# A change to a kernel

A Trainium2 kernel in raw Bass for eight cores. Each change is traced through the code before it is run; then its result is given, and at the end why.

## The inputs

From the reference program:

~~~python
kernel_name = 'mk_recurrent_d1_jaxref_r8_241f96'
_drawn_inputs = setup_inputs
def setup_inputs(seed: int=0):
    np.random.seed(seed)
    _w = jnp.asarray
    def _L0_attn_setup():
        import jax, jax.numpy as jnp
        import numpy as np
        H = 512
        D = H // 4
        key = jax.random.key(seed)
        k1, k2, k3, k4, k5 = jax.random.split(key, 5)
        x = jax.random.normal(k1, (4, 512, H), dtype=jnp.float32)
        s_in = 1.0 / np.sqrt(H)
        Wqkv = jax.random.normal(k2, (H, 3 * D), dtype=jnp.float32) * s_in
        bqkv = jax.random.normal(k3, (3 * D,), dtype=jnp.float32) * 0.01
        Wo = jax.random.normal(k4, (D, H), dtype=jnp.float32) * (1.0 / np.sqrt(D))
        bo = jax.random.normal(k5, (H,), dtype=jnp.float32) * 0.01
        return {'x': x, 'Wqkv': Wqkv, 'bqkv': bqkv, 'Wo': Wo, 'bo': bo}
    _L0_attn_in = _L0_attn_setup()
    def _L0_ffn_setup():
        import jax, jax.numpy as jnp
        import numpy as np
        H = 512
        I = 1792
        G = 128
        def dequant(q, s, g=G):
            O, In = q.shape
            return (q.reshape(O, In // g, g).astype(s.dtype) * s[:, :, None]).reshape(O, In)
        key = jax.random.key(seed)
        ks = jax.random.split(key, 7)
        x = jax.random.normal(ks[0], (2, 256, H), dtype=jnp.float32)
        def mk_qlinear(kq, ksc, out_d, in_d):
            q = jax.random.randint(kq, (out_d, in_d), -8, 8, dtype=jnp.int32)
            s = jax.random.uniform(ksc, (out_d, in_d // G), dtype=jnp.float32, minval=0.005, maxval=0.02)
            return (q, s)
        gate_q, gate_s = mk_qlinear(ks[1], ks[2], I, H)
        up_q, up_s = mk_qlinear(ks[3], ks[4], I, H)
        down_q, down_s = mk_qlinear(ks[5], ks[6], H, I)
        return {'x': x, 'gate_q': gate_q, 'gate_s': gate_s, 'up_q': up_q, 'up_s': up_s, 'down_q': down_q, 'down_s': down_s}
    _L0_ffn_in = _L0_ffn_setup()
    _d = {'L0_attn_x': _L0_attn_in['x'], 'L0_attn_Wqkv': _L0_attn_in['Wqkv'], 'L0_attn_bqkv': _L0_attn_in['bqkv'], 'L0_attn_Wo': _L0_attn_in['Wo'], 'L0_attn_bo': _L0_attn_in['bo'], 'L0_ffn_gate_q': _L0_ffn_in['gate_q'], 'L0_ffn_gate_s': _L0_ffn_in['gate_s'], 'L0_ffn_up_q': _L0_ffn_in['up_q'], 'L0_ffn_up_s': _L0_ffn_in['up_s'], 'L0_ffn_down_q': _L0_ffn_in['down_q'], 'L0_ffn_down_s': _L0_ffn_in['down_s']}
    _x0 = _d['L0_attn_x']
    _d['L0_attn_x'] = jax.random.normal(jax.random.fold_in(jax.random.key(seed), 1), (1, 2048, 512), dtype=_x0.dtype)
    del _x0
    return _d
def setup_inputs(seed=0):
    import zlib
    import numpy as np
    out = dict(_drawn_inputs(seed))
    spreads = {}
    factors = {'L0_attn_bo': 2.688}
    for name, (base, spread) in spreads.items():
        noise = np.random.default_rng([zlib.crc32(name.encode()), seed]).standard_normal(out[name].shape)
        drawn = base * np.exp(spread * noise) if base else spread * noise
        out[name] = jnp.asarray(drawn.astype(out[name].dtype))
    for name, factor in factors.items():
        out[name] = (out[name] * factor).astype(out[name].dtype)
    return out
~~~

## The kernel

This version passes the check below. Parts that the changes do not touch are left out, as marked.

~~~python
from contextlib import ExitStack
import concourse.bass as bass
from concourse import mybir
F32 = mybir.dt.float32
F16 = mybir.dt.float16
BF16 = mybir.dt.bfloat16
I32 = mybir.dt.int32
ALU = mybir.AluOpType
ACT = mybir.ActivationFunctionType
AX_X = mybir.AxisListType.X
AX_XY = mybir.AxisListType.XY
CORES = 8
P = 128
ROWS = 2048
OWN = ROWS // CORES
HID = 512
D = HID // 4
INNER = 1792
LN_EPS = 1e-5
HT = HID // P
OT = INNER // P
# ... lines 22 to 27 stand in the diff
POOL_NORMALISES = tuple(t for t in range(ROWS // P) if t not in ACT_NORMALISES)
KP = RT // 2
PAIRS = OT // 2
GATE_AT = 0
UP_AT = GATE_AT + OT * HT
DOWN_AT = UP_AT + OT * HT
BO_AT = DOWN_AT + HT * OT
# ... lines 35 to 44 left out
INVERSE_BITS = float((127 + 127) << 23)
# ... lines 46 to 48 left out
S_RING = 5
PV_LAG = 4
H_RING = 3
Y_RING = 4
G_RING = 3
F_RING = 5
WARM = 80
def ffn_items():
    def gate_up(u):
        return [(kind, 2 * u + b, g) for b in range(2) for g in range(HT) for kind in "gu"]
    def down(tile):
        return [("y", tile, j) for j in range(HT)]
    steps = []
    for u in range(PAIRS):
        gu = gate_up(u)
        if u == 0:
            steps.append(gu)
        elif u == 1:
            steps.append(gu + down(0) + down(1))
        elif u == 2:
            steps.append(gu)
        else:
            ys = down(2 * u - 4) + down(2 * u - 3)
            if u < PAIRS - 1:
                steps.append([item for n in range(HT) for item in gu[4 * n:4 * n + 4] + ys[2 * n:2 * n + 2]])
# ... lines 74 to 82 stand in the diff
POOL_Y = 8
FIRST_Y = 4
EARLY = FIRST_Y * HT
POOL_ADDS = (0, 1, 2, 4, 5)
AHEAD = EARLY + HT
MAIN = 2
# ... lines 89 to 95 stand in the diff
    return kind != "y" and tile in POOL_ADDS and at == HT - 1
def both_added(tile):
# ... lines 98 to 104 stand in the diff
        gate_up16 = sb("gate_up16", [P, 2 * HT, INNER], F16)
        gate16, up16 = gate_up16[:, 0:HT], gate_up16[:, HT:2 * HT]
        down16 = sb("down16", [P, OT, HID], F16)
        cols = sb("cols", [P, COLUMNS], F32)
        gate_col = cols[:, GATE_AT:UP_AT].rearrange("p (o g) -> p o g", g=HT)
        up_col = cols[:, UP_AT:DOWN_AT].rearrange("p (o g) -> p o g", g=HT)
        down_col = cols[:, DOWN_AT:BO_AT].rearrange("p (j t) -> p j t", t=OT)
        bo_col = cols[:, BO_AT:BQKV_AT]
        bqkv_col = cols[:, BQKV_AT:COLUMNS]
        gate_dq = sb("gate_dq", [P, OT, HT], F32)
        up_dq = sb("up_dq", [P, OT, HT], F32)
        down_dq = sb("down_dq", [P, HT, OT], F32)
        wqkv32 = sb("wqkv32", [P, HT, 3 * D], F32)
        wqkv16 = sb("wqkv16", [P, 2, HT, 3 * D], F16)
        wo32 = sb("wo32", [P, HID], F32)
        wo16 = sb("wo16", [P, 2, HID], F16)
        bqkv_sc = sb("bqkv_sc", [P, 3], F32)
        ident = sb("ident", [P, P], F32)
        ones16 = sb("ones16", [P, P], F16)
        shift_up = sb("shift_up", [P, P], BF16)
        absmax = sb("absmax", [P, 5], F32)
        absmax_all = sb("absmax_all", [P, 4], F32)
        ones_rows = sb("ones_rows", [4, P], F32)
# ... lines 128 to 136 stand in the diff
        attn_unscale = sb("attn_unscale", [P, 1], F32)
        act_warm = sb("act_warm", [P, 1], F32)
        xnT = sb("xnT", [P, 2, HT, ROWS], F16)
        bn6 = sb("bn6", [P, RT, 6], F32)
# ... lines 141 to 146 left out
        attnT = sb("attnT", [P, HT, OWN], F32)
        ysum = sb("ysum", [P, HT, OWN], F32)
        x_res = sb("x_res", [P, HT, OWN], F32)
        q32 = sb("q32", [P, OWN], F32)
        k32 = sb("k32", [P, 2, BANK], F32)
        q16 = sb("q16", [P, 2, OWN], F16)
        k16 = sb("k16", [P, 2, ROWS], F16)
        v16 = sb("v16", [P, 2, RT, D + 1], F16)
# ... lines 155 to 157 left out
        neg_max = sb("neg_max", [P, OWN], F16)
        p16 = sb("p16", [P, P_RING, 2, 2, OWN], F16)
        inv_sum = sb("inv_sum", [P, QT], F32)
        o_norm = sb("o_norm", [P, QT, D], F32)
        o16 = sb("o16", [P, 2, OWN], F16)
        with ExitStack() as rows_scope:
            x_rows = sb("x_rows", [P, RT, HID], F32, rows_scope)
        g32 = sb("g32", [P, G_RING, 2, OWN], F32)
        u32 = sb("u32", [P, G_RING, 2, OWN], F32)
        silu32 = sb("silu32", [P, 2, OWN], F32)
        h32 = sb("h32", [P, 2, 2, OWN], F32)
        h16 = sb("h16", [P, H_RING, 2, 2, OWN], F16)
        y_part = sb("y_part", [P, Y_RING, HT, OWN], F32)
        bank = [ctx.enter_context(nc.psum_tensor(f"bank{b}", [P, BANK], F32)) for b in range(8)]
# ... lines 172 to 174 left out
        ffn_ps, silu_ps = (bank[3], bank[4], bank[0], bank[1], bank[2]), bank[5]
        names = """weights_landed wo_landed scales_landed residual_landed gate_up_landed gate_up_rest_landed
            down_landed out_stored ident_zeroed ident_ready ones_ready v_ones_ready consts_ready absmax_ready absmax_turned row_max_ready row_diag_ready absmax_spread wo_absmax_ready wo_absmax_turned wo_max_ready wo_absmax_spread fit_ready wo_fit_ready w_scaled w_hi_ready wk_ready wqv_ready
            wo_hi_ready wo_ready qkv_scales_ready scales_ready stats_ready moments_ready var_ready mul_ready half_ready
            rstd_ready xn_ready xn_act_ready xn_transposed xn_hi_ready xn_lo_ready q_product
            k_product v_product q32_ready k32_ready q_hi_ready q_lo_ready
# ... lines 181 to 187 stand in the diff
        x_landed = [ctx.enter_context(nc.semaphore(f"x_landed_{c}")) for c in range(NG)]
        def drained(item):
            if drained_by_vector(item):
                return s["dve_drained"], DVE_ITEMS.index(item) + 1
            return s["act_drained"], ACT_ITEMS.index(item) + 1
        def produced(item):
            return s["ffn_product"], FFN_ITEMS.index(item) // 2 + 1
        def ffn_out(item):
            pair, half = divmod(FFN_ITEMS.index(item), 2)
            held = ffn_ps[(pair - AHEAD) % F_RING]
# ... lines 198 to 205 stand in the diff
            return score_ps[kp % S_RING].rearrange("p (k q) -> p k q", q=OWN)
        def xT_at(t):
            return (0, 1, 7)[t % 3] if t < GROUPS[3][0] else t % 2
        def xT_ps(t):
            return bank[xT_at(t)].rearrange("p (i r) -> p i r", r=P)
        def early(pair):
            return FFN_ITEMS[2 * pair:2 * pair + 2]
        def tiles_of(c):
            return range(*GROUPS[c])
        def rows_of(c):
            return slice(GROUPS[c][0] * P, GROUPS[c][1] * P)
# ... lines 217 to 220 left out
        outv = outT.rearrange("(j p) r -> p j r", p=P)
        block = ctx.enter_context(nc.Block())
        @block.sync
        def _(sp):
            xv = x.rearrange("(t p) h -> p t h", p=P)
            for c in range(NG):
# ... lines 227 to 232 stand in the diff
                sp.dma_start(outv[:, j, :], x_res[:, j, :]).then_inc(s["out_stored"], 16)
            sp.wait_ge(s["out_stored"], 16 * HT)
        @block.gpsimd
        def _(pool):
# ... lines 237 to 247 left out
            nc.gpsimd.memset(ysum[:], 0.0).then_inc(s["ysum_zeroed"], 1)
            def normalise(t):
                pool.wait_ge(s["rstd_ready"], group_of(t) + 1)
                nc.gpsimd.tensor_scalar(x_rows[:, t, :], x_rows[:, t, :], x_mul[:, t:t + 1],
                                        x_add[:, t:t + 1], ALU.mult, ALU.add
                                        ).then_inc(s["xn_ready"], 1)
            def scale_w(m):
                part = slice(m * D, (m + 1) * D)
                pool.wait_ge(s["fit_ready"], 1)
                nc.gpsimd.tensor_scalar(wqkv32[:, :, part], wqkv32[:, :, part], fit[:, 0:1], 0.0,
                                        ALU.mult, ALU.add).then_inc(s["w_scaled"], 1)
            def w_lo(m, n):
                part = slice(m * D, (m + 1) * D)
                pool.wait_ge(s["w_scaled"], n - 1)
                pool.wait_ge(s["w_hi_ready"], n)
                nc.gpsimd.tensor_tensor(wqkv16[:, 1, :, part], wqkv32[:, :, part],
                                        wqkv16[:, 0, :, part], ALU.subtract).then_inc(s["wqv_ready"], 1)
            def split_q():
                pool.wait_ge(s["q32_ready"], 1)
                pool.wait_ge(s["q_hi_ready"], 1)
                nc.gpsimd.tensor_tensor(q16[:, 1, :], q32[:], q16[:, 0, :], ALU.subtract
                                        ).then_inc(s["q_lo_ready"], 1)
            def split_k(c):
                pool.wait_ge(s["k32_ready"], c + 1)
                pool.wait_ge(s["k_hi_ready"], c + 1)
                nc.gpsimd.tensor_tensor(k16[:, 1, rows_of(c)], k32[:, c % 2, 0:width(c)],
                                        k16[:, 0, rows_of(c)], ALU.subtract
                                        ).then_inc(s["k_lo_ready"], 1)
            def normalise_group(c):
                tiles = slice(*GROUPS[c])
# ... lines 278 to 283 left out
                nc.gpsimd.tensor_tensor(x_add[:, tiles], minus_mean[:, tiles], x_mul[:, tiles], ALU.mult
# ... lines 285 to 290 left out
            first, rest = slice(0, FIRST_Y * P), slice(FIRST_Y * P, INNER)
            def add_y(tile):
                js = [j for j in range(HT) if not drained_by_vector(("y", tile, j))]
                pool.wait_ge(*drained(("y", tile, js[-1])))
                if tile == 0:
                    pool.wait_ge(s["ysum_zeroed"], 1)
                else:
                    pool.wait_ge(s["y_added"], tile)
                nc.gpsimd.tensor_tensor(ysum[:, js[0]:], ysum[:, js[0]:],
                                        y_part[:, tile % Y_RING, js[0]:], ALU.add
                                        ).then_inc(s["y_added"], 1)
            def h_lo(u):
                pool.wait_ge(s["h_hi_ready"], u + 1)
                nc.gpsimd.tensor_tensor(h16[:, u % H_RING, 1], h32[:, u % 2], h16[:, u % H_RING, 0],
                                        ALU.subtract).then_inc(s["h_lo_ready"], 1)
            def add_gate_up(tile):
                for n, (kind, dst) in enumerate((("g", g32), ("u", u32))):
                    pool.wait_ge(*drained((kind, tile, HT - 1)))
                    pool.wait_ge(*drained((kind, tile, HT - 2)))
                    nc.gpsimd.tensor_tensor(dst[:, tile // 2 % G_RING, tile % 2, :],
# ... lines 311 to 316 stand in the diff
            load_weights(gate_up16[:, :, rest], gate_up_q[:, :, rest], "gate_up_rest_landed")
            scale_w(0)
            scale_w(2)
# ... lines 320 to 322 left out
            load_weights(down16[:], down_q, "down_landed")
            split_k(0)
            split_q()
            normalise_group(3)
# ... lines 327 to 332 stand in the diff
            add_gate_up(1)
            add_gate_up(2)
# ... lines 335 to 340 stand in the diff
                if u == MAIN:
                    add_gate_up(FIRST_Y)
                if u < PAIRS:
# ... lines 344 to 350 left out
            for n, j in enumerate(POOL_LAST):
                pool.wait_ge(s["final_silu"], j + 1)
                pool.wait_ge(s["attn_stored"], j + 1)
                nc.gpsimd.tensor_tensor(ysum[:, j, :], ysum[:, j, :], attnT[:, j, :], ALU.mult
                                        ).then_inc(s["final_pool_scaled"], 1)
                pool.wait_ge(s["final_pool_scaled"], n + 1)
                nc.gpsimd.tensor_tensor(x_res[:, j, :], ysum[:, j, :], x_res[:, j, :], ALU.add
                                        ).then_inc(s["final_pool_ready"], 1)
        @block.scalar
        def _(act):
            act.dma_start(wqkv32[:], wqkv.rearrange("(i p) f -> p i f", p=P)
                          ).then_inc(s["weights_landed"], 16)
            act.dma_start(cols[:], columns).then_inc(s["scales_landed"], 16)
            def xn_hi(t):
                act.wait_ge(s["xn_transposed"], t + 1)
                nc.scalar.activation(xnT[:, 0, :, t * P:(t + 1) * P],
                                     xT_ps(t), ACT.Copy
                                     ).then_inc(s["xn_hi_ready"], 1)
            def w_hi(m):
                part = slice(m * D, (m + 1) * D)
                if m == 1:
                    nc.scalar.activation(wqkv16[:, 0, :, part], wqkv32[:, :, part], ACT.Copy,
                                         scale=fit[:, 0:1]).then_inc(s["w_hi_ready"], 1)
                else:
                    act.wait_ge(s["w_scaled"], 1 if m == 0 else 2)
                    nc.scalar.activation(wqkv16[:, 0, :, part], wqkv32[:, :, part], ACT.Copy
# ... lines 377 to 405 left out
            def drain(item):
                kind, tile, at = item
                act.wait_ge(*produced(item))
                if kind == "y":
                    if tile >= Y_RING:
                        act.wait_ge(s["y_added"], tile - Y_RING + 1)
# ... lines 412 to 414 left out
                elif added_by_pool(item):
                    if tile >= Y_RING:
                        act.wait_ge(s["y_added"], tile - Y_RING + 1)
# ... lines 418 to 420 left out
                else:
                    if tile // 2 >= G_RING:
                        act.wait_ge(s["h_ready"], tile // 2 - G_RING + 1)
                    dst = (g32 if kind == "g" else u32)[:, tile // 2 % G_RING, tile % 2, :]
                    scale = (gate_dq if kind == "g" else up_dq)[:, tile, at:at + 1]
                nc.scalar.activation(dst, ffn_out(item), ACT.Copy, scale=scale
                                     ).then_inc(s["act_drained"], 1)
            def silu(u):
# ... lines 429 to 432 left out
                else:
                    act.wait_ge(*drained(("g", 2 * u + 1, HT - 1)))
                if u:
                    act.wait_ge(s["h_ready"], u)
                if u == 1:
                    act.wait_ge(*drained(early(AHEAD - 2)[1]))
                nc.scalar.activation(silu_of(u), g32[:, u % G_RING], ACT.Silu).then_inc(s["silu_done"], 1)
            def h_hi(u):
                act.wait_ge(s["h_ready"], u + 1)
                if u >= H_RING:
                    act.wait_ge(*produced(("y", 2 * (u - H_RING) + 1, HT - 1)))
# ... lines 444 to 491 left out
            for kp in range(KP):
# ... lines 493 to 501 left out
                if kp == 5:
                    act.wait_ge(s["wo_fit_ready"], 1)
                    nc.scalar.activation(wo16[:, 0, :], wo32[:], ACT.Copy, scale=fit[:, 3:4]
                                         ).then_inc(s["wo_hi_ready"], 1)
            drain_early(AHEAD - 2)
            drain_early(AHEAD - 1)
            def o_hi():
                act.wait_ge(s["o_transposed"], 1)
                nc.scalar.activation(o16[:, 0, :], tail_ps[:, 0:OWN], ACT.Identity,
                                     bias=bqkv_sc[:, 2:3]).then_inc(s["o_hi_ready"], 1)
            def store_attention(j):
                act.wait_ge(s["attn_product"], j + 1)
                src = (tail_ps, o_ps)[j // 2][:, (j % 2) * OWN:(j % 2 + 1) * OWN]
                nc.scalar.activation(attnT[:, j, :], src, ACT.Identity, scale=attn_unscale[:, 0:1],
                                     bias=bo_col[:, j:j + 1]).then_inc(s["attn_stored"], 1)
            u_last = PAIRS - 1
# ... lines 518 to 531 stand in the diff
                    if n == 2 and u < PAIRS:
                        silu(u - 1)
                    if n == 6 and u < PAIRS:
                        h_hi(u - 1)
                    if n == 8 and u == u_last:
                        last_silu(0)
                    if n == 2 and u == u_last + 1:
                        last_h_hi(1)
                    drain(item)
                if u == MAIN:
# ... lines 542 to 555 stand in the diff
            for n, j in enumerate(POOL_LAST):
                act.wait_ge(s["final_pool_ready"], n + 1)
                act.dma_start(outv[:, j, :], x_res[:, j, :]).then_inc(s["out_stored"], 16)
        @block.vector
        def _(dve):
            small = [0]
            def chain(op):
                small[0] += 1
                op.then_inc(s["dve_small"], 1)
                dve.wait_ge(s["dve_small"], small[0])
            def row_statistics(c, first=0, last=4):
                if first == 0:
                    dve.wait_ge(x_landed[c], 16)
                for t in tiles_of(c)[first:last]:
# ... lines 570 to 572 left out
            def moments(c):
                dve.wait_ge(s["stats_ready"], c + 1)
                for t in tiles_of(c):
                    last = nc.vector.bn_aggr(mean_var[:, t, :], bn6[:, t, :])
                last.then_inc(s["moments_ready"], 1)
                if c == 3:
                    split_v(0)
                tiles = slice(*GROUPS[c])
                dve.wait_ge(s["moments_ready"], c + 1)
                nc.vector.tensor_scalar(var_eps[:, tiles], mean_var[:, tiles, 1], X_SCALE ** -2,
                                        LN_EPS * X_SCALE ** -2, ALU.mult, ALU.add)
                nc.vector.tensor_scalar(minus_mean[:, tiles], mean_var[:, tiles, 0], -1.0, None, ALU.mult
# ... lines 585 to 588 left out
            def xn_lo(c, first=0, last=4):
                for t in tiles_of(c)[first:last]:
                    dve.wait_ge(s["xn_hi_ready"], t + 1)
                    nc.vector.tensor_tensor(xnT[:, 1, :, t * P:(t + 1) * P],
                                            xT_ps(t),
                                            xnT[:, 0, :, t * P:(t + 1) * P], ALU.subtract
                                            ).then_inc(s["xn_lo_ready"], 1)
            def split_v(c):
                dve.wait_ge(s["v_hi_ready"], c + 1)
                t0, t1 = GROUPS[c]
                nc.vector.scalar_tensor_tensor(v16[:, 1, t0:t1, 0:D],
                                               v_ps[:, 0:width(c)].rearrange("p (t d) -> p t d", d=D),
                                               qkv_unscale[:, 0:1], v16[:, 0, t0:t1, 0:D],
                                               ALU.mult, ALU.subtract).then_inc(s["v_lo_ready"], 1)
            def wk_lo():
                part = slice(D, 2 * D)
# ... lines 605 to 608 left out
            def reduce_scores(c):
                for qt in range(QT):
                    item = c * QT + qt
                    dve.wait_ge(s["max_product"], item + 1)
                    nc.vector.reduce_max(max_parts[:, qt, c:c + 1], max_ps[item % 2][:, 0:width(c)], AX_X
                                         ).then_inc(s["max_reduced"], 1)
            def accumulate(item):
                kind, tile, at = item
                dve.wait_ge(*produced(item))
                if kind == "y":
                    scale = down_dq[:, at, tile:tile + 1]
                    dst = ysum[:, at, :]
                    if drained_by_vector(("y", tile - 1, at)):
                        dve.wait_ge(*drained(("y", tile - 1, at)))
                    else:
                        dve.wait_ge(s["y_added"], tile)
                else:
                    dve.wait_ge(*drained((kind, tile, at - 1)))
                    dst = (g32 if kind == "g" else u32)[:, tile // 2 % G_RING, tile % 2, :]
                    scale = (gate_dq if kind == "g" else up_dq)[:, tile, at:at + 1]
                nc.vector.scalar_tensor_tensor(dst, ffn_out(item), scale, dst, ALU.mult, ALU.add
                                               ).then_inc(s["dve_drained"], 1)
            def make_h(u):
# ... lines 632 to 636 left out
                else:
                    dve.wait_ge(*drained(("u", 2 * u + 1, HT - 1)))
                if u >= 2:
                    dve.wait_ge(s["h_lo_ready"], u - 1)
                nc.vector.tensor_tensor(h32[:, u % 2], silu_of(u), u32[:, u % G_RING], ALU.mult
# ... lines 642 to 644 left out
                    accumulate(item)
            def powers_of_two(of):
                chain(nc.vector.tensor_scalar(bound[:, of], bound[:, of], 2.0 ** -20, None, ALU.max))
                chain(nc.vector.tensor_scalar(fit[:, of].bitcast(I32), bound[:, of].bitcast(I32),
# ... lines 649 to 654 stand in the diff
            dve.wait_ge(s["scales_landed"], 16)
            nc.vector.reduce_max(absmax[:, 1:2], bqkv_col, AX_X, apply_absolute_value=True)
            nc.vector.reduce_max(absmax[:, 2:3], gate_col, AX_XY, apply_absolute_value=True)
            nc.vector.reduce_max(absmax[:, 3:4], up_col, AX_XY, apply_absolute_value=True
# ... lines 659 to 661 left out
            nc.vector.reduce_max(row_max[:], turned_ps[0:4, :], AX_X).then_inc(s["row_max_ready"], 1)
            dve.wait_ge(s["row_max_ready"], 1)
            nc.vector.tensor_scalar(row_diag[:], ident[0:4, 0:4], row_max[:, 0:1], None, ALU.mult
# ... lines 665 to 668 left out
            chain(nc.vector.tensor_copy(absmax_all[:], spread_ps))
            nc.vector.tensor_scalar(bound[:, 2:3], absmax_all[:, 2:3], absmax_all[:, 3:4],
                                    FFN_L1 * FFN_L1, ALU.mult, ALU.mult)
            nc.vector.tensor_copy(bound[:, 0:1], absmax_all[:, 0:1])
            chain(nc.vector.scalar_tensor_tensor(bound[:, 1:2], absmax_all[:, 0:1], QKV_L1,
                                                 absmax_all[:, 1:2], ALU.mult, ALU.add))
            powers_of_two(slice(0, 3)).then_inc(s["fit_ready"], 1)
# ... lines 676 to 678 left out
            chain(nc.vector.tensor_scalar(unfit[:, 0:3].bitcast(I32), fit[:, 0:3].bitcast(I32), -1.0,
                                          INVERSE_BITS, ALU.mult, ALU.add))
            nc.vector.tensor_scalar(qkv_unscale[:], unfit[:, 0:1], fit[:, 1:2], 1.0 / X_SCALE,
                                    ALU.mult, ALU.mult)
            nc.vector.tensor_scalar(bqkv_sc[:], bqkv_col, fit[:, 1:2], None, ALU.mult
# ... lines 684 to 692 left out
            nc.vector.tensor_scalar(exp_scale[:], unfit[:, 1:2], unfit[:, 1:2], float(D) ** -0.5,
                                    ALU.mult, ALU.mult)
            nc.vector.tensor_scalar(shift_less[:], fit[:, 1:2], fit[:, 1:2],
                                    PROB_EXP * LN2 * float(D) ** 0.5, ALU.mult, ALU.mult)
            nc.vector.tensor_scalar(gate_dq[:], gate_col, 1.0 / X_SCALE, None, ALU.mult)
            nc.vector.tensor_scalar(up_dq[:], up_col, fit[:, 2:3], 1.0 / X_SCALE, ALU.mult, ALU.mult)
            nc.vector.tensor_scalar(down_dq[:], down_col, unfit[:, 2:3], None, ALU.mult
# ... lines 700 to 702 left out
            accumulate_early(1)
            split_v(2)
            accumulate_early(2)
            reduce_scores(2)
# ... lines 707 to 712 stand in the diff
            nc.vector.reduce_max(absmax[:, 4:5], wo32[:], AX_X, apply_absolute_value=True
                                 ).then_inc(s["wo_absmax_ready"], 1)
            reduce_scores(4)
            dve.wait_ge(s["scales_ready"], 1)
            dve.wait_ge(s["max_reduced"], NG * QT)
            nc.vector.reduce_max(max_col[:], max_parts[:], AX_X).then_inc(s["max_done"], 1)
            dve.wait_ge(s["max_done"], 1)
            nc.vector.tensor_scalar(max_less[:], max_col[:], shift_less[:, 0:1], -(2.0 ** -SHIFT_EXP),
                                    ALU.subtract, ALU.mult).then_inc(s["max_moved"], 1)
            dve.wait_ge(s["max_moved"], 1)
            for qt in range(QT):
                last = nc.vector.tensor_scalar(neg_max[:, qt * P:(qt + 1) * P], ident[:],
                                               max_less[:, qt:qt + 1], None, ALU.mult)
            last.then_inc(s["shift_ready"], 1)
            def fit_wo():
                dve.wait_ge(s["wo_absmax_spread"], 1)
                chain(nc.vector.tensor_copy(bound[:, 3:4], spread_ps[:, 0:1]))
                powers_of_two(slice(3, 4)).then_inc(s["wo_fit_ready"], 1)
                dve.wait_ge(s["wo_fit_ready"], 1)
                chain(nc.vector.tensor_scalar(unfit[:, 3:4].bitcast(I32), fit[:, 3:4].bitcast(I32), -1.0,
                                              INVERSE_BITS, ALU.mult, ALU.add))
                nc.vector.tensor_tensor(attn_unscale[:], unfit[:, 3:4], unfit[:, 1:2], ALU.mult)
            def wo_lo():
                dve.wait_ge(s["wo_hi_ready"], 1)
                nc.vector.scalar_tensor_tensor(wo16[:, 1, :], wo32[:], fit[:, 3:4], wo16[:, 0, :],
                                               ALU.mult, ALU.subtract).then_inc(s["wo_ready"], 1)
# ... lines 739 to 742 left out
            for kp in range(KP):
# ... lines 744 to 749 left out
                nc.vector.tensor_tensor(p16[:, kp % P_RING, 1], scores_of(kp),
                                        p16[:, kp % P_RING, 0], ALU.subtract
                                        ).then_inc(s["p_lo_ready"], 1)
                if kp == 0:
                    dve.wait_ge(s["wo_absmax_turned"], 1)
                    nc.vector.reduce_max(wo_max[:], turned_ps[0:1, :], AX_X).then_inc(s["wo_max_ready"], 1)
# ... lines 756 to 759 left out
            def normalise_o():
# ... lines 761 to 764 left out
                for qt in range(QT):
                    last = nc.vector.tensor_scalar(o_norm[:, qt, :], sums[:, qt, 0:D],
                                                   inv_sum[:, qt:qt + 1], None, ALU.mult)
                last.then_inc(s["o_scaled"], 1)
            def split_o():
                dve.wait_ge(s["o_hi_ready"], 1)
                nc.vector.scalar_tensor_tensor(o16[:, 1, :], tail_ps[:, 0:OWN], bqkv_sc[:, 2:3],
                                               o16[:, 0, :], ALU.add, ALU.subtract
                                               ).then_inc(s["o_lo_ready"], 1)
            u_last = PAIRS - 1
# ... lines 775 to 785 stand in the diff
                for n, item in enumerate(i for i in FFN_STEPS[u] if drained_by_vector(i)):
                    if u == MAIN and n == 5:
                        normalise_o()
                    if n == (4 if u == MAIN else 3) and u < PAIRS:
                        make_h(u - 1)
                    if u == MAIN + 1 and n == 0:
                        split_o()
                    if u == u_last and n == 9:
# ... lines 794 to 804 stand in the diff
                nc.vector.tensor_tensor(last_silu_at(j), last_silu_at(j), attnT[:, j, :], ALU.mult
                                        ).then_inc(s["final_scaled"], 1)
                dve.wait_ge(s["residual_landed"], 16)
                dve.wait_ge(s["final_scaled"], n + 1)
                nc.vector.tensor_tensor(x_res[:, j, :], last_silu_at(j), x_res[:, j, :], ALU.add
                                        ).then_inc(s["final_ready"], 1)
        @block.tensor
        def _(pe):
            def transpose_xn(t):
# ... lines 814 to 820 left out
                for i in range(HT):
                    last = nc.tensor.transpose(bank[xT_at(t)][:, i * P:(i + 1) * P],
                                               x_rows[:, t, i * P:(i + 1) * P], ident[:])
                last.then_inc(s["xn_transposed"], 1)
# ... lines 825 to 844 left out
            def project(out, w0, rows):
                for i in range(HT):
                    for w, a in SPLITS:
                        last = nc.tensor.matmul(out, wqkv16[:, w, i, w0:w0 + D], xnT[:, a, i, rows],
# ... lines 849 to 851 left out
            def project_q():
                pe.wait_ge(s["wqv_ready"], 1)
                project(q_ps[:, 0:OWN], 0, slice(0, OWN)).then_inc(s["q_product"], 1)
# ... lines 855 to 861 left out
            def project_v(c, tiles):
# ... lines 863 to 867 left out
                for t in tiles:
                    n = t - GROUPS[c][0]
                    for i in range(HT):
                        for a, w in SPLITS:
                            last = nc.tensor.matmul(v_ps[:, n * D:(n + 1) * D],
# ... lines 873 to 876 left out
                if tiles[-1] == GROUPS[c][1] - 1:
                    last.then_inc(s["v_product"], 1)
# ... lines 879 to 890 left out
            def wait_for_pair(pair):
                for item in FFN_ITEMS[2 * pair:2 * pair + 2]:
                    pe.wait_ge(*drained(item))
            def ffn_product(item):
                kind, tile, at = item
                n = FFN_ITEMS.index(item)
                pair = n // 2
                if n % 2 == 0:
# ... lines 899 to 908 left out
                    elif pair < AHEAD:
                        wait_for_pair(pair - 2)
                    elif pair < AHEAD + F_RING:
                        if pair == AHEAD:
                            pe.wait_ge(s["gate_up_rest_landed"], 16)
                        pe.wait_ge(s["p_lo_ready"], KP - S_RING + 1 + pair - AHEAD)
# ... lines 915 to 924 stand in the diff
                    if kind == "y":
                        w = down16[:, tile, at * P:(at + 1) * P]
                        moving = h16[:, tile // 2 % H_RING, part, tile % 2, :]
                    else:
                        w = (gate16 if kind == "g" else up16)[:, at, tile * P:(tile + 1) * P]
                        moving = xnT[:, part, at, 0:OWN]
# ... lines 931 to 936 stand in the diff
            pe.wait_ge(s["ones_ready"], 2)
            keep_busy(WARM)
            pe.wait_ge(s["ident_ready"], 1)
# ... lines 940 to 999 left out
            def subtract_maximum(kp):
# ... lines 1001 to 1003 left out
                for b in range(2):
                    last = nc.tensor.matmul(score_ps[kp % S_RING][:, b * OWN:(b + 1) * OWN], shift_up[:],
                                            neg_max[:], start=False, stop=(b == 1))
                last.then_inc(s["score_product"], 1)
            def weighted_values(kp):
# ... lines 1009 to 1013 left out
                for b in range(2):
                    for qt in range(QT):
                        for n, (w, a) in enumerate(SPLITS):
                            last = nc.tensor.matmul(o_ps[:, qt * (D + 1):(qt + 1) * (D + 1)],
# ... lines 1018 to 1022 left out
                last.then_inc(s["pv_product"], 1)
            def transpose_o():
                pe.wait_ge(s["o_scaled"], 1)
                wait_for_pair(AHEAD - 1)
                for qt in range(QT):
                    last = nc.tensor.transpose(tail_ps[:, qt * P:(qt + 1) * P], o_norm[:, qt, :], ident[:])
                last.then_inc(s["o_transposed"], 1)
            def attention_out():
                pe.wait_ge(s["wo_ready"], 1)
                pe.wait_ge(s["o_lo_ready"], 1)
                for j in range(HT):
                    out = (tail_ps, o_ps)[j // 2][:, (j % 2) * OWN:(j % 2 + 1) * OWN]
                    for n, (a, b) in enumerate(SPLITS):
                        last = nc.tensor.matmul(out, wo16[:, a, j * P:(j + 1) * P], o16[:, b, :],
                                                start=(n == 0), stop=(n == 2))
                    last.then_inc(s["attn_product"], 1)
# ... lines 1039 to 1055 left out
            made = 2 * AHEAD
            for kp in range(KP - PV_LAG, KP):
                weighted_values(kp)
                if kp < KP - 2:
                    early_product(AHEAD - 2 + kp - (KP - PV_LAG))
                if KP - PV_LAG < kp < KP - 1:
                    ffn_product(FFN_ITEMS[made])
                    ffn_product(FFN_ITEMS[made + 1])
                    made += 2
            for n, item in enumerate(FFN_ITEMS):
                if n >= made:
                    ffn_product(item)
                if n == 2 * AHEAD + 17:
# ... lines 1069 to 1074 stand in the diff
    import concourse.bacc as bacc
    from concourse.bass_utils import run_bass_kernel_spmd
    def columns(a, width):
        a = np.asarray(a).reshape(-1, P, width)
        return a.transpose(1, 0, 2)
    def grouped(q):
        q = np.asarray(q)
        return q.T.reshape(-1, P, q.shape[0]).transpose(1, 0, 2)
    x = np.asarray(L0_attn_x)[0]
    per_output = np.concatenate([columns(a, width).reshape(P, -1) for a, width in (
        (L0_ffn_gate_s, HT), (L0_ffn_up_s, HT), (L0_ffn_down_s, OT), (L0_attn_bo, 1),
# ... lines 1086 to 1091 stand in the diff
    shared = {name: np.ascontiguousarray(a) for name, a in shared.items()}
    maps = []
    for core in range(CORES):
        r0 = core * OWN
        own_first = np.concatenate([x[r0:], x[:r0]])
        maps.append({"x": np.ascontiguousarray(own_first),
                     "xT": np.ascontiguousarray(x[r0:r0 + OWN].T), **shared})
# ... lines 1099 to 1101 left out
    out = nc.dram_tensor("outT", (HID, OWN), F32, kind="ExternalOutput").ap()
    build(nc, *args, out)
    result = run_bass_kernel_spmd(nc, maps, core_ids=list(range(CORES)))
    rows = [np.asarray(result.results[core]["outT"]).T for core in range(CORES)]
    return np.concatenate(rows)[None]
~~~

## The check

Each version is built for the chip and then run in the instruction-level simulator with its race detector on. The run must end, and the outputs must be finite and agree with the reference within bounds. A version can fail by a data race, a semaphore race, a deadlock, NaN or inf, wrong values, a read of memory that it has not written, or a refusal by the build. The simulator fills memory that was never written with NaN and refuses most reads of bytes that still belong to an earlier tile.

## Change 1, to the kernel above

~~~diff
--- before.py
+++ after.py
@@ -22,6 +22,8 @@
 RT = ROWS // P
 QT = OWN // P
 BANK = 512
+WHOLE = 2
+WHOLE_FROM = OT - WHOLE
 GROUPS = ((0, 2), (2, 4), (4, 8), (8, 12), (12, 16))
 NG = len(GROUPS)
 ACT_NORMALISES = (1, 3, 6, 10, 14)
@@ -74,9 +76,6 @@
             else:
                 steps.append(gu[:4] + ys[:2] + gu[4:8] + ys[2:4] + gu[8:] + ys[4:])
     steps.append(down(OT - 4) + down(OT - 3))
-    last = down(OT - 2) + down(OT - 1)
-    last.sort(key=lambda item: item[2] // 2)
-    steps.append(last)
     return steps
 FFN_STEPS = ffn_items()
 FFN_ITEMS = [item for step in FFN_STEPS for item in step]
@@ -89,7 +88,7 @@
 def drained_by_vector(item):
     kind, tile, at = item
     if kind == "y":
-        return tile >= OT - 2 or (tile > POOL_Y and at < 2)
+        return tile > POOL_Y and at < 2
     return 0 < at < (HT - 1 if tile in POOL_ADDS else HT)
 def added_by_pool(item):
     kind, tile, at = item
@@ -98,7 +97,7 @@
     return 2 * POOL_ADDS.index(tile) + 2
 DVE_ITEMS = [i for i in FFN_ITEMS if drained_by_vector(i)]
 ACT_ITEMS = [i for i in FFN_ITEMS if not drained_by_vector(i)]
-def build(nc, x, xT, wqkv, wo, columns, gate_up_q, down_q, outT):
+def build(nc, x, xT, wqkv, wo, columns, down_rows, gate_up_q, down_q, outT):
     with ExitStack() as ctx:
         def sb(name, shape, dt, scope=ctx):
             return scope.enter_context(nc.sbuf_tensor(name, shape, dt))
@@ -128,9 +127,13 @@
         row_max = sb("row_max", [4, 1], F32)
         row_diag = sb("row_diag", [4, 4], F32)
         wo_max = sb("wo_max", [1, 1], F32)
-        bound = sb("bound", [P, 4], F32)
-        fit = sb("fit", [P, 4], F32)
-        unfit = sb("unfit", [P, 4], F32)
+        bound = sb("bound", [P, 5], F32)
+        fit = sb("fit", [P, 5], F32)
+        unfit = sb("unfit", [P, 5], F32)
+        down_max = sb("down_max", [P, 1], F32)
+        y_unscale = sb("y_unscale", [P, 1], F32)
+        down32 = sb("down32", [P, WHOLE, HID], F32)
+        down_lo = sb("down_lo", [P, WHOLE, HID], F16)
         qkv_unscale = sb("qkv_unscale", [P, 1], F32)
         exp_scale = sb("exp_scale", [P, 1], F32)
         shift_less = sb("shift_less", [P, 1], F32)
@@ -181,7 +184,7 @@
             k_hi_ready k_lo_ready v_hi_ready v_lo_ready max_product max_reduced max_done max_moved
             shift_ready score_product exp_done p_hi_ready p_lo_ready pv_product
             sum_inverted o_scaled o_transposed o_hi_ready o_lo_ready
-            attn_product attn_stored last_h_lo_ready dve_small ysum_zeroed ffn_product dve_drained act_drained
+            attn_product attn_stored last_h_lo_ready down_rows_landed down_fit_ready down_fitted down_scaled down_hi_made down_lo_made y_done y_joined dve_small ysum_zeroed ffn_product dve_drained act_drained
             gu_added silu_done h_ready h_hi_ready h_lo_ready y_added final_silu final_scaled
             final_ready final_pool_scaled final_pool_ready""".split()
         s = {n: ctx.enter_context(nc.semaphore(n)) for n in names}
@@ -198,8 +201,14 @@
             if pair < AHEAD:
                 held = (bank[7], bank[6])[pair % 2] if pair < EARLY - 1 else (bank[5], bank[7])[pair % 2]
             return held[:, half * OWN:(half + 1) * OWN]
+        def whole_pair(j):
+            return len(FFN_ITEMS) // 2 + j // 2
+        def whole_out(j):
+            return ffn_ps[(whole_pair(j) - AHEAD) % F_RING][:, (j % 2) * OWN:(j % 2 + 1) * OWN]
         def silu_of(u):
             return silu_ps.rearrange("p (b r) -> p b r", r=OWN) if u else silu32[:]
+        def last_silu_of(b):
+            return silu32[:, b] if b else silu_of(PAIRS - 1)[:, b]
         def last_silu_at(j):
             return ysum[:, j, :] if j in POOL_LAST else bank[6 + j % 2][:, 0:OWN]
         def scores_of(kp):
@@ -227,6 +236,8 @@
                 t0, t1 = GROUPS[c]
                 sp.dma_start(x_rows[:, t0:t1, :], xv[:, t0:t1, :]).then_inc(x_landed[c], 16)
             sp.dma_start(wo32[:], wo).then_inc(s["wo_landed"], 16)
+            sp.dma_start(down32[:].rearrange("p t h -> p (t h)"), down_rows.partition_broadcast(P)
+                         ).then_inc(s["down_rows_landed"], 16)
             sp.dma_start(x_res[:], xT.rearrange("(j p) r -> p j r", p=P)).then_inc(s["residual_landed"], 16)
             for n, j in enumerate(DVE_LAST):
                 sp.wait_ge(s["final_ready"], n + 1)
@@ -311,6 +322,22 @@
                                             dst[:, tile // 2 % G_RING, tile % 2, :],
                                             y_part[:, tile % Y_RING, n, :], ALU.add
                                             ).then_inc(s["gu_added"], 1)
+            def fit_down_rows():
+                pool.wait_ge(s["down_rows_landed"], 16)
+                pool.wait_ge(s["down_fit_ready"], 1)
+                nc.gpsimd.tensor_scalar(down32[:], down32[:], fit[:, 4:5], 0.0, ALU.mult, ALU.add
+                                        ).then_inc(s["down_fitted"], 1)
+            def make_whole_down():
+                whole = down16[:, WHOLE_FROM:]
+                pool.wait_ge(s["down_landed"], 16)
+                pool.wait_ge(s["down_fitted"], 1)
+                nc.gpsimd.tensor_tensor(down32[:], whole, down32[:], ALU.mult
+                                        ).then_inc(s["down_scaled"], 1)
+                pool.wait_ge(s["down_scaled"], 1)
+                nc.gpsimd.tensor_copy(whole, down32[:]).then_inc(s["down_hi_made"], 1)
+                pool.wait_ge(s["down_hi_made"], 1)
+                nc.gpsimd.tensor_tensor(down_lo[:], down32[:], whole, ALU.subtract
+                                        ).then_inc(s["down_lo_made"], 1)
             normalise_group(0)
             load_weights(gate_up16[:, :, first], gate_up_q[:, :, first], "gate_up_landed")
             normalise_group(1)
@@ -327,6 +354,7 @@
             split_k(1)
             normalise_group(4)
             split_k(2)
+            fit_down_rows()
             split_k(3)
             add_gate_up(0)
             split_k(4)
@@ -335,6 +363,7 @@
             for kp in range(KP):
                 if kp == 2:
                     h_lo(0)
+                    make_whole_down()
             add_y(0)
             add_y(1)
             for u in range(MAIN, len(FFN_STEPS)):
@@ -518,14 +547,12 @@
             def last_silu(b):
                 act.wait_ge(*drained(("g", 2 * u_last + b, HT - 1)))
                 act.wait_ge(s["h_ready"], u_last)
-                if b:
-                    act.wait_ge(s["last_h_lo_ready"], b)
-                nc.scalar.activation(silu_of(u_last)[:, b], g32[:, u_last % G_RING, b], ACT.Silu
+                nc.scalar.activation(last_silu_of(b), g32[:, u_last % G_RING, b], ACT.Silu
                                      ).then_inc(s["silu_done"], 1)
             def last_h_hi(b):
                 act.wait_ge(s["h_ready"], u_last + b + 1)
                 act.wait_ge(*produced(("y", 2 * (u_last - H_RING) + 1, HT - 1)))
-                nc.scalar.activation(h16[:, u_last % H_RING, 0, b], silu_of(u_last)[:, b], ACT.Copy
+                nc.scalar.activation(h16[:, u_last % H_RING, 0, b], last_silu_of(b), ACT.Copy
                                      ).then_inc(s["h_hi_ready"], 1)
             for u in range(MAIN, len(FFN_STEPS)):
                 for n, item in enumerate(i for i in FFN_STEPS[u] if not drained_by_vector(i)):
@@ -542,14 +569,14 @@
                     o_hi()
                 if u == u_last:
                     last_h_hi(0)
+                    last_silu(1)
                     store_attention(0)
-                    last_silu(1)
                 if u == u_last + 1:
                     for j in range(1, HT - 1):
                         store_attention(j)
             store_attention(HT - 1)
             for j in range(HT):
-                act.wait_ge(*drained(("y", OT - 1, j)))
+                act.wait_ge(s["y_joined"], j + 1)
                 if j == DVE_LAST[0]:
                     act.wait_ge(s["attn_stored"], HT)
                 nc.scalar.activation(last_silu_at(j), ysum[:, j, :], ACT.Silu).then_inc(s["final_silu"], 1)
@@ -649,6 +676,23 @@
                                               0x7F800000, None, ALU.bitwise_and))
                 return nc.vector.tensor_scalar(fit[:, of].bitcast(I32), fit[:, of].bitcast(I32), -1.0,
                                                SCALE_BITS, ALU.mult, ALU.add)
+            def fit_down():
+                dve.wait_ge(s["down_rows_landed"], 16)
+                chain(nc.vector.reduce_max(down_max[:], down32[:], AX_XY, apply_absolute_value=True))
+                chain(nc.vector.tensor_scalar(bound[:, 4:5], down_max[:], 8.0, None, ALU.mult))
+                powers_of_two(slice(4, 5)).then_inc(s["down_fit_ready"], 1)
+                dve.wait_ge(s["down_fit_ready"], 1)
+                chain(nc.vector.tensor_scalar(unfit[:, 4:5].bitcast(I32), fit[:, 4:5].bitcast(I32), -1.0,
+                                              INVERSE_BITS, ALU.mult, ALU.add))
+                chain(nc.vector.tensor_tensor(y_unscale[:], unfit[:, 4:5], unfit[:, 2:3], ALU.mult))
+            def join_y(j):
+                if j < 2:
+                    dve.wait_ge(*drained(("y", WHOLE_FROM - 1, j)))
+                else:
+                    dve.wait_ge(s["y_added"], WHOLE_FROM)
+                dve.wait_ge(s["y_done"], j // 2 + 1)
+                nc.vector.scalar_tensor_tensor(ysum[:, j, :], whole_out(j), y_unscale[:, 0:1], ysum[:, j, :],
+                                               ALU.mult, ALU.add).then_inc(s["y_joined"], 1)
             statistics(0)
             dve.wait_ge(s["weights_landed"], 16)
             nc.vector.reduce_max(absmax[:, 0:1], wqkv32[:], AX_XY, apply_absolute_value=True)
@@ -707,6 +751,7 @@
             xn_lo(4)
             accumulate_early(5)
             split_v(3)
+            fit_down()
             accumulate_early(6)
             reduce_scores(3)
             dve.wait_ge(s["wo_landed"], 16)
@@ -775,11 +820,11 @@
             def make_last_h(b):
                 dve.wait_ge(s["silu_done"], u_last + b + 1)
                 dve.wait_ge(*drained(("u", 2 * u_last + b, HT - 1)))
-                nc.vector.tensor_tensor(silu_of(u_last)[:, b], silu_of(u_last)[:, b], u32[:, u_last % G_RING, b],
+                nc.vector.tensor_tensor(last_silu_of(b), last_silu_of(b), u32[:, u_last % G_RING, b],
                                         ALU.mult).then_inc(s["h_ready"], 1)
             def last_h_lo(b):
                 dve.wait_ge(s["h_hi_ready"], u_last + b + 1)
-                nc.vector.tensor_tensor(h16[:, u_last % H_RING, 1, b], silu_of(u_last)[:, b],
+                nc.vector.tensor_tensor(h16[:, u_last % H_RING, 1, b], last_silu_of(b),
                                         h16[:, u_last % H_RING, 0, b], ALU.subtract
                                         ).then_inc(s["last_h_lo_ready"], 1)
             for u in range(MAIN, len(FFN_STEPS)):
@@ -794,11 +839,13 @@
                         make_last_h(0)
                     if u == u_last and n == 12:
                         last_h_lo(0)
-                    if u == u_last + 1 and n == 2:
+                    if u == u_last + 1 and n == 1:
                         last_h_lo(1)
                     accumulate(item)
                 if u == u_last:
                     make_last_h(1)
+            for j in range(HT):
+                join_y(j)
             for n, j in enumerate(DVE_LAST):
                 dve.wait_ge(s["final_silu"], j + 1)
                 dve.wait_ge(s["attn_stored"], j + 1)
@@ -915,10 +962,7 @@
                     else:
                         wait_for_pair(pair - F_RING)
                 if kind == "y":
-                    if tile // 2 == PAIRS - 1:
-                        pe.wait_ge(s["last_h_lo_ready"], tile % 2 + 1)
-                    else:
-                        pe.wait_ge(s["h_lo_ready"], tile // 2 + 1)
+                    pe.wait_ge(s["h_lo_ready"], tile // 2 + 1)
                     if tile == 0 and at == 0:
                         pe.wait_ge(s["down_landed"], 16)
                 for part in range(2):
@@ -931,6 +975,21 @@
                     last = nc.tensor.matmul(ffn_out(item), w, moving, start=(part == 0), stop=(part == 1))
                 if n % 2:
                     last.then_inc(s["ffn_product"], 1)
+            def whole_down(tile, j):
+                n = tile - WHOLE_FROM
+                if n == 0 and j % 2 == 0:
+                    wait_for_pair(whole_pair(j) - F_RING)
+                if j == 0:
+                    pe.wait_ge(s["last_h_lo_ready"], n + 1)
+                    pe.wait_ge(s["down_lo_made"], 1)
+                out = slice(j * P, (j + 1) * P)
+                hi, lo = down16[:, tile, out], down_lo[:, n, out]
+                for part, (w, a) in enumerate(((hi, 0), (lo, 0), (hi, 1))):
+                    last = nc.tensor.matmul(whole_out(j), w, h16[:, tile // 2 % H_RING, a, n, :],
+                                            start=(n == 0 and j % 2 == 0 and part == 0),
+                                            stop=(n == WHOLE - 1 and j % 2 == 1 and part == 2))
+                if n == WHOLE - 1 and j % 2 == 1:
+                    last.then_inc(s["y_done"], 1)
             def early_product(pair):
                 for item in early(pair):
                     ffn_product(item)
@@ -1069,6 +1128,9 @@
                     transpose_o()
                 if n == 2 * AHEAD + 27:
                     attention_out()
+            for tile in range(WHOLE_FROM, OT):
+                for j in range(HT):
+                    whole_down(tile, j)
 def kernel(L0_attn_x, L0_attn_Wqkv, L0_attn_bqkv, L0_attn_Wo, L0_attn_bo, L0_ffn_gate_q,
            L0_ffn_gate_s, L0_ffn_up_q, L0_ffn_up_s, L0_ffn_down_q, L0_ffn_down_s):
     import numpy as np
@@ -1086,6 +1148,7 @@
         (L0_attn_bqkv, 1))], axis=1)
     shared = {
         "wqkv": np.asarray(L0_attn_Wqkv), "wo": np.asarray(L0_attn_Wo), "columns": per_output,
+        "down_rows": np.asarray(L0_ffn_down_s).T[WHOLE_FROM:].reshape(-1),
         "gate_up_q": np.concatenate([grouped(L0_ffn_gate_q), grouped(L0_ffn_up_q)], axis=1),
         "down_q": grouped(L0_ffn_down_q),
     }
~~~

### Trace

1. The hunks, in order:
- Constants `WHOLE = 2`, `WHOLE_FROM = 12`.
- `ffn_items` loses its last step (y tiles 12, 13), and `drained_by_vector` loses `tile >= OT - 2`.
- `build` takes `down_rows`.
- SBUF: `bound`, `fit`, `unfit` widen to 5; new `down_max`, `y_unscale`, `down32` (4096 B), `down_lo` (2048 B).
- Eight new semaphores.
- `whole_pair`, `whole_out` (PSUM), `last_silu_of`.
- SP: broadcast DMA into `down32`.
- Pool: `fit_down_rows`, `make_whole_down`, and their two calls.
- ACT: `last_silu` and `last_h_hi` use `last_silu_of`; `last_silu(1)` moves ahead of `store_attention(0)`; the final silu waits on `y_joined`.
- DVE: `fit_down`, `join_y`, `make_last_h` and `last_h_lo` use `last_silu_of`, and `last_h_lo(1)` at n == 1.
- PE: the y wait is simplified; `whole_down` is added with its loop.
- Host: `down_rows` enters `shared`.

2. Item counts. Gate/up items: 7 × 16 = 112. y items: tiles 0..11, 48. The total is 160, so 80 pairs. `len(FFN_STEPS)` is 8, steps 0..7; step 7 starts at item 152, pair 76, and holds y tiles 10 and 11. `n == 2 * AHEAD + 27` is 67, below 160, so `attention_out` is still issued. In step 7 ACT has (10,2), (10,3), (11,2), (11,3); DVE has (10,0), (10,1), (11,0), (11,1). Both `n == 2` on ACT and `n == 1` on DVE are reached.

3. Does Pool still add tiles 10 and 11? `join_y` for j ≥ 2 needs `y_added` ≥ 12. The add calls inside `for u in range(MAIN, len(FFN_STEPS))` are left out. The old step 8 had to be excluded there, because `js` was empty for tiles 12 and 13. Whether the exclusion is written through `PAIRS` or through the list's length is not printed. Nothing printed shows a missing add.

4. PSUM for the whole tiles. `whole_pair` is 80 for j 0, 1 and 81 for j 2, 3. (80−20)%5 = 0 gives bank 3; (81−20)%5 = 1 gives bank 4. At tile 12, j=0 waits for pair 75 and j=2 for pair 76, the previous holders of those banks. Pairs 77, 78, 79 are in banks 0, 1, 2, so draining them does not collide with these writes.

5. Accumulation bits. `start=(n == 0 and j % 2 == 0 and part == 0)` clears bank 3 at the first j=0 matmul. The Trainium skill's PSUM page says `first_mm` clears the whole bank over the written quadrants, and later matmuls overwrite clear columns and add to set ones. j=0 parts 1, 2 add; j=1 part 0 finds clear columns and overwrites, then adds. Tile 13 uses no start and adds to all. Bank 4 behaves alike. The missing `first_mm` for j=1 and j=3 is therefore right, since the columns are disjoint.

6. Who reads those sums? `y_done` rises at tile 13, j=1, and again at j=3. `join_y(0)` and `join_y(1)` wait for 1, `join_y(2)` and `join_y(3)` for 2. DVE reads bank 3 while PE may write bank 4: different banks. For j < 2 the wait is `drained(("y", 11, j))`, DVE's own last update of that `ysum` part. Tile 9 waited for `y_added` 9, and Pool's tiles 9..11 add only `ysum[:, 2:]`. ACT then waits `y_joined` ≥ j+1 before reading `ysum[:, j]`. Closed.

7. `last_silu(1)` lost `act.wait_ge(s["last_h_lo_ready"], b)`. Does it collide in bank 5? `last_silu_of(1)` is `silu32[:, 1]`, in SBUF, so only half 0 remains in bank 5. Half 0 runs ACT silu (`silu_done` 7), DVE multiply (`h_ready` 7), ACT copy (`h_hi_ready` 7), DVE subtract: each waits for the previous. `silu32` was last used at u = 0; `act.wait_ge(s["h_ready"], u_last)` is 6, past that reader. For b=1 the counts are 8, 8, 8, then `last_h_lo_ready` 2. Closed.

8. Can the new order deadlock? After step 6's drains ACT does `last_h_hi(0)`, which needs `h_ready` 7 from DVE at n == 9, then `last_silu(1)`, which needs gate tile 13 drained by DVE in step 6. DVE waits for `last_h_hi(0)` at n == 12. Is ACT's `last_silu(1)` gate drain behind that wait? It is later in ACT's queue than `last_h_hi(0)`, so DVE is freed first. `make_last_h(1)` closes DVE's step 6. In step 7 DVE drains (10,0), then waits for `last_h_hi(1)`, which follows ACT's (10,2) and (10,3), pair 77. PE needs pair 72 drained for it, all in step 6, and `y_added` 7 for ACT concerns tile 6. No cycle through (10,1).

9. `h16` slot 6%3 = 0 was held by u = 3, tiles 6 and 7; `last_h_hi` waits for `produced(("y", 7, 3))`. `whole_down` reads `h16[:, 0, a, n, :]` after `last_h_lo_ready` n+1, and that subtract followed the high copy. Both parts are written.

10. The weights on Pool. The DMA fills `down32` [P, 1024]; DVE and Pool both wait for `down_rows_landed` 16. DVE's reduction is chained before `down_fit_ready`, so Pool's in-place scaling cannot overtake that read. Next: `down_fitted`, `down_scaled`, `down_hi_made`, `down_lo_made`, each waited on. PE reads tiles 0..11 of `down16` meanwhile; Pool writes 12 and 13 only. PE waits `down_lo_made` at j=0. All operands are SBUF, legal for Pool.

11. Does `fit_down_rows`, ahead of `split_k(3)`, form a cycle? DVE reaches `fit_down` after `xn_lo(4)`, `accumulate_early(5)` and `split_v(3)`. `normalise_group(4)` precedes the new Pool wait. `split_v(3)` needs V of group 3 through PE and ACT; whether PE waits for `k_lo_ready` 4 before that product is left out. The k32 ring of two needs at most `split_k(2)` for group 4, which also precedes. Printed lines show no cycle.

12. Values. Row t of `down_s.T[12:]` holds the scale per output h, matching `down16[p, t, h]` with input group t. The weight is q·s·fit4, h carries fit2, and `y_unscale` = unfit4·unfit2, the counterpart of `down_dq`'s unfit2. `bound` is 8·max s, covering |q| ≤ 8. High and low fp16 parts give three products, dropping only low×low. `y_unscale` is chained before use. The dict order wqkv, wo, columns, down_rows, gate_up_q, down_q matches the signature; the declaration lines are left out.

13. Space. Growth is about 6.2 KiB; `P_RING` is not printed, so an exact sum cannot be formed. The printed buffers without `p16`, counting the scoped rows as reused, come to roughly 170 KiB, well below 208 KiB for a modest ring.

14. Weighing. No fault follows from printed lines. The riskiest new access is DVE's read of banks 3 and 4 in `join_y`, closed by `dve.wait_ge(s["y_done"], j // 2 + 1)` and the clearing rule of step 5. The residue is the hidden Pool loop and PE order, where a fault would be a deadlock. The forecast is a pass.

Verdict before the run: it passes the check (chance of passing: 82 in 100).

### Result

The version passed the check. It also gave the right result on a Trainium2 chip.

## Why change 1 passed

A near version failed with a data race:

~~~text
PsumBankConflict: PSUM bank conflict (core 0): DVE READ(bank5) and the earlier Activation WRITE(bank5) both use PSUM bank 5, partitions 0-31, and nothing orders them: the earlier instruction is Activation instruction #153 and engine DVE is only synchronized with Activation instructions through #152.
Prior Instruction I-628 : ACT Activation wait:S[h_ready]>=6 out=[dt.float32@bank5_set+256:[[512, 128], [1, 256]]] in=[dt.float32@g32_set+256:[[1536, 128], [1, 256]], 0, 1, 0] func=ActivationFunctionType.Silu  update:S[silu_done]++1
[cut]
~~~

From that version to this one:

~~~diff
--- before.py
+++ after.py
@@ -208,4 +208,6 @@
         def silu_of(u):
             return silu_ps.rearrange("p (b r) -> p b r", r=OWN) if u else silu32[:]
+        def last_silu_of(b):
+            return silu32[:, b] if b else silu_of(PAIRS - 1)[:, b]
         def last_silu_at(j):
             return ysum[:, j, :] if j in POOL_LAST else bank[6 + j % 2][:, 0:OWN]
@@ -546,10 +548,10 @@
                 act.wait_ge(*drained(("g", 2 * u_last + b, HT - 1)))
                 act.wait_ge(s["h_ready"], u_last)
-                nc.scalar.activation(silu_of(u_last)[:, b], g32[:, u_last % G_RING, b], ACT.Silu
+                nc.scalar.activation(last_silu_of(b), g32[:, u_last % G_RING, b], ACT.Silu
                                      ).then_inc(s["silu_done"], 1)
             def last_h_hi(b):
                 act.wait_ge(s["h_ready"], u_last + b + 1)
                 act.wait_ge(*produced(("y", 2 * (u_last - H_RING) + 1, HT - 1)))
-                nc.scalar.activation(h16[:, u_last % H_RING, 0, b], silu_of(u_last)[:, b], ACT.Copy
+                nc.scalar.activation(h16[:, u_last % H_RING, 0, b], last_silu_of(b), ACT.Copy
                                      ).then_inc(s["h_hi_ready"], 1)
             for u in range(MAIN, len(FFN_STEPS)):
@@ -819,9 +821,9 @@
                 dve.wait_ge(s["silu_done"], u_last + b + 1)
                 dve.wait_ge(*drained(("u", 2 * u_last + b, HT - 1)))
-                nc.vector.tensor_tensor(silu_of(u_last)[:, b], silu_of(u_last)[:, b], u32[:, u_last % G_RING, b],
+                nc.vector.tensor_tensor(last_silu_of(b), last_silu_of(b), u32[:, u_last % G_RING, b],
                                         ALU.mult).then_inc(s["h_ready"], 1)
             def last_h_lo(b):
                 dve.wait_ge(s["h_hi_ready"], u_last + b + 1)
-                nc.vector.tensor_tensor(h16[:, u_last % H_RING, 1, b], silu_of(u_last)[:, b],
+                nc.vector.tensor_tensor(h16[:, u_last % H_RING, 1, b], last_silu_of(b),
                                         h16[:, u_last % H_RING, 0, b], ALU.subtract
                                         ).then_inc(s["last_h_lo_ready"], 1)
~~~

The most fragile place is bank 5. This change drops `act.wait_ge(s["last_h_lo_ready"], b)` for b = 1, the line that in the kernel before it kept ACT's second silu behind DVE's last read of half 0.

The near version wrote `silu_of(u_last)[:, b]`, so `last_silu(1)` put half 1 at `bank5_set+256` straight after `last_h_hi(0)`. It waits only for its gate drain and for `h_ready` of 6. The message gives that write as Activation #153, with DVE synchronized through #152. The DVE reader is not printed. It is likely `last_h_lo(0)`, whose `h_hi_ready` wait is met by the instruction before #153.

The rule comes from the message and from the Trainium skill's PSUM page: two engines conflict on a bank and quadrant even at disjoint columns.

Here `return silu32[:, b] if b else silu_of(PAIRS - 1)[:, b]` puts half 1 in SBUF. Only half 0 stays in bank 5, and its four accesses are chained by `silu_done`, `h_ready` and `h_hi_ready` at 7. `silu32` is free by then, because `h_ready` of 6 lies past `make_h(0)`, its last earlier reader.

The trace in hindsight. The forecast was right. Step 7 decided it: it names the lost wait, the move of half 1 to SBUF and the chain on half 0. Step 14 ranks `join_y` as the riskiest access, while the near run points to bank 5.

Step 13 is false twice. "about 6.2 KiB": the growth is 4096 + 2048 + 12 + 8 = 6164 B, about 6.0 KiB. "roughly 170 KiB": the printed buffers without `p16` sum to about 180,000 B, near 176 KiB. Both leave room.

Steps 3, 11 and 12 rested partly on left-out lines: Pool's loop, PE's order and the tensor declarations. The passing run settles those doubts for this build.

To carry over. When a change removes a wait between two engines that use halves of one PSUM bank, check every pair of accesses by bank and quadrant, disjoint columns included. If one half moves to SBUF, check also that the new buffer's earlier reader has finished.
